# A change to a kernel

A Trainium2 kernel in Tile for eight cores. Each change is traced through the code before it is run; then its result is given, and at the end why.

## The inputs

From the reference program:

~~~python
kernel_name = 'mk_adj_ffn_d1_adj_r2_58db5b'
~~~

The reference program's inputs, by name, type and shape, before any split over the cores:

~~~text
x: bfloat16 [16, 512, 256]
adj: bfloat16 [16, 512, 512]
L0_gnn_W1: bfloat16 [512, 256]
L0_gnn_b1: bfloat16 [512]
L0_gnn_gamma: bfloat16 [512]
L0_gnn_beta: bfloat16 [512]
L0_gnn_W2: bfloat16 [256, 512]
L0_gnn_b2: bfloat16 [256]
L0_ffn_router_w: bfloat16 [256, 4]
L0_ffn_router_b: bfloat16 [4]
L0_ffn_expert_w: bfloat16 [4, 256, 256]
L0_ffn_expert_b: bfloat16 [4, 256]
L0_ffn_out_w: bfloat16 [256, 256]
L0_ffn_out_b: bfloat16 [256]
L0_ffn_norm_w: bfloat16 [256]
~~~

## The kernel

This version passes the check below.

~~~python
import concourse.bass as bass
import concourse.tile as tile
from concourse import mybir
from concourse.replica_groups import get_cc_xor_peer_info
F32 = mybir.dt.float32
BF = mybir.dt.bfloat16
ALU = mybir.AluOpType
ACT = mybir.ActivationFunctionType
AX = mybir.AxisListType
ALL = ("core_a", "core_b", "hbm")
def input_shard_spec():
    return {"x": (ALL, None, None), "adj": (ALL, None, None)}
def kernel(tc, ins, outs):
    nc = tc.nc
    out = outs[0]
    x, adj = ins["x"], ins["adj"]
    v, s, g, pe = nc.vector, nc.scalar, nc.gpsimd, nc.tensor
    with (
        tc.tile_pool(name="const", bufs=1) as cp,
        tc.tile_pool(name="work", bufs=2) as wp,
        tc.tile_pool(name="small", bufs=2) as sp,
        tc.tile_pool(name="unit", bufs=1) as up,
        tc.psum_pool(name="ps", bufs=4) as pp,
    ):
        ring = [0]
        def bank(shape, dt=F32):
            return pp.tile(shape, dt, tag=f"b{ring[0]}", name="b")
        xs, adjs = [], []
        for n in range(2):
            xs.append(cp.tile([128, 4, 256], BF, name=f"x{n}"))
            adjs.append(cp.tile([128, 4, 512], BF, name=f"adj{n}"))
        w1 = cp.tile([128, 4, 256], BF, name="w1")
        w2 = cp.tile([128, 2, 512], BF, name="w2")
        ew = cp.tile([128, 2, 4, 256], BF, name="ew")
        ow = cp.tile([128, 2, 256], BF, name="ow")
        rw = cp.tile([128, 2, 4], BF, name="rw")
        b1c = cp.tile([128, 4], BF, name="b1c")
        ew0 = cp.tile([128, 4, 256], BF, name="ew0")
        gam = cp.tile([128, 512], BF, name="gam")
        bet = cp.tile([128, 512], BF, name="bet")
        b2b = cp.tile([128, 256], BF, name="b2b")
        rbb = cp.tile([128, 4], BF, name="rbb")
        obb = cp.tile([128, 256], BF, name="obb")
        nwb = cp.tile([128, 256], BF, name="nwb")
        def row(name):
            t = ins[name]
            return t[:].rearrange("(o f) -> o f", o=1).partition_broadcast(128)
        s.preload_act_table_set("silu_and_others")
        warm = cp.tile([128, 128], BF, name="warm")
        v.memset(warm[:], 0.0)
        wps = bank([128, 512])
        for _ in range(6):
            pe.matmul(wps[:], lhsT=warm[:, 0:128], rhs=warm[:].unsqueeze(1).to_broadcast([128, 4, 128]), start=True, stop=True)
        adj0 = adj[0].rearrange("(p j) d -> p j d", j=4)
        for jj in range(2):
            nc.sync.dma_start(out=adjs[0][:, 2 * jj:2 * jj + 2, :], in_=adj0[:, 2 * jj:2 * jj + 2, :])
        nc.sync.dma_start(out=xs[0][:], in_=x[0].rearrange("(p j) d -> p j d", j=4))
        nc.sync.dma_start(out=w1[:], in_=ins["L0_gnn_W1"][:, :].rearrange("(a p) d -> p a d", p=128))
        nc.sync.dma_start(out=adjs[1][:], in_=adj[1].rearrange("(p j) d -> p j d", j=4))
        nc.sync.dma_start(out=xs[1][:], in_=x[1].rearrange("(p j) d -> p j d", j=4))
        nc.sync.dma_start(out=w2[:], in_=ins["L0_gnn_W2"][:, :].rearrange("(a p) d -> p a d", p=128))
        nc.sync.dma_start(out=b1c[:], in_=ins["L0_gnn_b1"][:].rearrange("(a p) -> p a", p=128))
        nc.sync.dma_start(out=gam[:], in_=row("L0_gnn_gamma"))
        nc.sync.dma_start(out=bet[:], in_=row("L0_gnn_beta"))
        nc.sync.dma_start(out=b2b[:], in_=row("L0_gnn_b2"))
        rtw = ins["L0_ffn_router_w"]
        exw = ins["L0_ffn_expert_w"]
        nc.sync.dma_start(out=rw[:, 0, :], in_=rtw[0:128, :])
        nc.sync.dma_start(out=rw[0:127, 1, :], in_=rtw[129:256, :])
        nc.sync.dma_start(out=rw[127:128, 1, :], in_=ins["L0_ffn_router_b"][:].rearrange("(o e) -> o e", o=1))
        nc.sync.dma_start(out=rbb[:], in_=rtw[128:129, :].partition_broadcast(128))
        nc.sync.dma_start(out=ew[:, 0, :, :], in_=exw[:, 0:128, :].rearrange("e p h -> p e h"))
        nc.sync.dma_start(out=ew[0:127, 1, :, :], in_=exw[:, 129:256, :].rearrange("e p h -> p e h"))
        nc.sync.dma_start(out=ew[127:128, 1, :, :], in_=ins["L0_ffn_expert_b"][:, :].rearrange("(o e) h -> o e h", o=1))
        nc.sync.dma_start(out=ew0[:], in_=exw[:, 128:129, :].rearrange("e o h -> o e h").partition_broadcast(128))
        nc.sync.dma_start(out=ow[:], in_=ins["L0_ffn_out_w"][:, :].rearrange("(a p) h -> p a h", p=128))
        nc.sync.dma_start(out=obb[:], in_=row("L0_ffn_out_b"))
        nc.sync.dma_start(out=nwb[:], in_=row("L0_ffn_norm_w"))
        xfs = []
        for i in range(4):
            t = cp.tile([128, 2, 258], BF, name=f"xf_{i}")
            v.memset(t[:, :, 256:257], 1.0)
            xfs.append(t)
        ident = cp.tile([128, 128], BF, name="ident")
        g.memset(ident[:], 0.0)
        g.affine_select(
            out=ident[:], in_=ident[:], compare_op=ALU.not_equal, fill=1.0, base=0,
            pattern=[[-1, 128]], channel_multiplier=1,
        )
        ident4 = cp.tile([128, 128, 4], BF, name="ident4")
        for e in range(4):
            g.tensor_copy(out=ident4[:, :, e], in_=ident[:])
        onec = cp.tile([128, 1], BF, name="onec")
        v.memset(onec[:], 1.0)
        mhalf = cp.tile([128, 4], F32, name="mhalf")
        v.memset(mhalf[:], -0.5)
        thr = cp.tile([128, 4, 4], F32, name="thr")
        v.memset(thr[:], 0.0)
        for i in range(4):
            v.memset(thr[:, i, i:i + 1], 1.0)
            if i:
                v.memset(thr[:, i, 0:i], -1.2e-38)
        uid = [0]
        def rsqrt(dst, src, arg, eps, op0=ALU.max, eng=v):
            w = dst.shape[-1]
            uid[0] += 1
            t = sp.tile([128, w], F32, name=f"rsq_t{uid[0]}")
            eng.tensor_scalar(out=t[:], in0=src, scalar1=arg, scalar2=eps, op0=op0, op1=ALU.add)
            return lambda lo, hi: g.tensor_tensor(out=dst[:, lo:hi], in0=t[:, lo:hi], in1=mhalf[:, lo:hi], op=ALU.pow)
        st_ = [dict(), dict()]
        def on(n, f, *args):
            ring[0] = n
            return f(n, *args)
        def hmask(n, j):
            q = st_[n]
            if "hs" not in q:
                q["hs"] = wp.tile([128, 4, 512], BF, name="hs")
            v.tensor_scalar(out=q["hs"][:, j, :], in0=adjs[n][:, j, :], scalar1=0.0, scalar2=None, op0=ALU.not_equal)
        def hflip(n):
            q = st_[n]
            q["ht"] = wp.tile([128, 4, 512], BF, name="ht")
            tps = [bank([128, 2, 512], BF) for _ in range(2)]
            for jj, kk in ((0, 0), (0, 1), (1, 0), (1, 1)):
                for j in (2 * jj, 2 * jj + 1):
                    for k2 in range(2):
                        k = 2 * kk + k2
                        pe.transpose(out=tps[kk][:, k2, j * 128:(j + 1) * 128],
                                     in_=q["hs"][:, j, k * 128:(k + 1) * 128], identity=ident[:])
            s.copy(out=q["ht"][:, 0:2, :], in_=tps[0][:])
            q["tp"] = tps[1]
        def hflip_out(n):
            v.tensor_copy(out=st_[n]["ht"][:, 2:4, :], in_=st_[n]["tp"][:])
        def count(n):
            q = st_[n]
            cps = bank([128, 8])
            for k in range(4):
                for j in range(4):
                    pe.matmul(cps[:, k:k + 1], lhsT=q["hs"][:, j, k * 128:(k + 1) * 128], rhs=onec[:],
                              start=(j == 0), stop=(j == 3))
                pe.matmul(cps[:, 4 + k:5 + k], lhsT=adjs[n][:, 0, k * 128:(k + 1) * 128], rhs=ident[:, 0:1],
                          start=True, stop=True)
            q["cps"] = cps
        def count_out(n):
            q = st_[n]
            cps = q["cps"]
            be = sp.tile([128, 4], F32, name="be")
            wc = sp.tile([128, 4], BF, name="wc")
            v.tensor_scalar(out=be[:], in0=cps[:, 0:4], scalar1=1.0, scalar2=None, op0=ALU.max)
            v.tensor_copy(out=wc[:], in_=cps[:, 4:8])
            v.reciprocal(out=be[:], in_=be[:])
            q.update(be=be, wc=wc)
        def ln1_stats(n, j):
            q = st_[n]
            if j == 0:
                q["st"] = sp.tile([128, 4, 6], F32, name="st_a")
            v.bn_stats(out=q["st"][:, j, :], in_=xs[n][:, j, :])
        def ln1_rs(n):
            q = st_[n]
            mv = q["mv"] = sp.tile([128, 4, 2], F32, name="mv_a")
            q["rs1"] = sp.tile([128, 4], F32, name="rs_a")
            for j in range(4):
                v.bn_aggr(out=mv[:, j, :], in_=q["st"][:, j, :])
            p_ = rsqrt(q["rs1"][:], mv[:, :, 1], 0.0, 1e-5)
            p_(0, 2)
            p_(2, 4)
        def ln1_norm(n, js=(0, 1, 2, 3)):
            q = st_[n]
            if 0 in js:
                q["xl"] = wp.tile([128, 4, 256], BF, name="xln")
            xl = q["xl"]
            for j in js:
                v.tensor_scalar(
                    out=xl[:, j, :], in0=xs[n][:, j, :], scalar1=q["mv"][:, j, 0:1], scalar2=q["rs1"][:, j:j + 1],
                    op0=ALU.subtract, op1=ALU.mult,
                )
        def deg(n):
            q = st_[n]
            dps = bank([128, 4])
            for j in range(4):
                for k in range(4):
                    pe.matmul(dps[:, j:j + 1], lhsT=q["ht"][:, k, j * 128:(j + 1) * 128], rhs=q["wc"][:, k:k + 1],
                              start=(k == 0), stop=(k == 3))
            d0 = sp.tile([128, 4], F32, name="d0")
            v.tensor_scalar(out=d0[:], in0=dps[:], scalar1=1.2e-38, scalar2=None, op0=ALU.max)
            yield
            v.reciprocal(out=d0[:], in_=d0[:])
            yield
            dnc = q["dn"] = sp.tile([128, 4], F32, name="dnc")
            v.scalar_tensor_tensor(out=dnc[:], in0=dps[:], scalar=0.0, in1=d0[:], op0=ALU.is_gt, op1=ALU.mult)
            yield
            dnh = q["dnh"] = sp.tile([128, 4], BF, name="dnh")
            v.tensor_copy(out=dnh[:], in_=dnc[:])
            yield
        def deg_row(n):
            q = st_[n]
            dbp = bank([128, 512])
            for j in range(4):
                pe.matmul(dbp[:, j * 128:(j + 1) * 128], lhsT=q["dnh"][:, j:j + 1].to_broadcast([128, 128]),
                          rhs=ident[:], start=True, stop=True)
            q["db"] = wp.tile([128, 512], BF, name="db")
            s.copy(out=q["db"][:], in_=dbp[:])
        def xbias_cols(n):
            q = st_[n]
            nb = sp.tile([128, 4], F32, name="nb")
            r1 = sp.tile([128, 4], F32, name="r1")
            v.scalar_tensor_tensor(out=nb[:], in0=q["mv"][:, :, 0], scalar=-1.0, in1=q["rs1"][:], op0=ALU.mult,
                                   op1=ALU.mult)
            v.tensor_scalar(out=r1[:], in0=q["rs1"][:], scalar1=1.0, scalar2=None, op0=ALU.add)
            q.update(nb=nb, r1=r1)
        def xbias(n):
            q = st_[n]
            nb, r1 = q["nb"], q["r1"]
            xbt = q["xb"] = wp.tile([128, 4, 256], BF, name="xb")
            for j in range(4):
                s.activation(out=xbt[:, j, :], in_=xs[n][:, j, :], func=ACT.Identity, scale=r1[:, j:j + 1],
                             bias=nb[:, j:j + 1])
                g.tensor_tensor(out=xbt[:, j, :], in0=xbt[:, j, :], in1=b2b[:], op=ALU.add)
        w1t = cp.tile([128, 2, 512], BF, name="w1t")
        w2t = cp.tile([128, 4, 256], BF, name="w2t")
        bWb = cp.tile([128, 256], F32, name="bWb")
        def weights1(_):
            tp = bank([128, 2, 512], BF)
            for d in range(2):
                for a in range(4):
                    pe.transpose(out=tp[:, d, a * 128:(a + 1) * 128], in_=w1[:, a, d * 128:(d + 1) * 128],
                                 identity=ident[:])
            return lambda: s.copy(out=w1t[:], in_=tp[:])
        w2g = cp.tile([128, 2, 512], F32, name="w2g")
        w2b = cp.tile([128, 2, 512], BF, name="w2b")
        sm = cp.tile([128, 2], F32, name="w2sum")
        bw = cp.tile([128, 2], F32, name="w2bw")
        w2c = cp.tile([128, 2, 512], BF, name="w2c")
        bwh = cp.tile([128, 2], BF, name="w2bwh")
        w2junk = cp.tile([128, 512], BF, name="w2junk")
        def w2_gamma(a):
            g.tensor_tensor(out=w2g[:, a, :], in0=w2[:, a, :], in1=gam[:], op=ALU.mult)
        def w2_gamma_sum(a):
            s.activation(out=w2junk[:], in_=w2g[:, a, :], func=ACT.Copy, accum_out=sm[:, a:a + 1])
        def w2_beta(a):
            g.tensor_tensor(out=w2b[:, a, :], in0=w2[:, a, :], in1=bet[:], op=ALU.mult)
        def w2_beta_sum(a):
            s.activation(out=w2junk[:], in_=w2b[:, a, :], func=ACT.Copy, accum_out=bw[:, a:a + 1])
        def w2_mean():
            v.tensor_scalar(out=sm[:], in0=sm[:], scalar1=1.0 / 512, scalar2=None, op0=ALU.mult)
        def w2_center(a):
            v.tensor_scalar(out=w2c[:, a, :], in0=w2g[:, a, :], scalar1=sm[:, a:a + 1], scalar2=512.0 ** 0.5,
                            op0=ALU.subtract, op1=ALU.mult)
        def w2_transpose(_):
            tp2 = bank([128, 4, 256], BF)
            for h in range(4):
                for a in range(2):
                    pe.transpose(out=tp2[:, h, a * 128:(a + 1) * 128], in_=w2c[:, a, h * 128:(h + 1) * 128],
                                 identity=ident[:])
            s.copy(out=w2t[:], in_=tp2[:])
        def bias_row(_):
            bp = bank([128, 256])
            for a in range(2):
                pe.matmul(bp[:, a * 128:(a + 1) * 128], lhsT=bwh[:, a:a + 1].to_broadcast([128, 128]), rhs=ident[:],
                          start=True, stop=True)
            s.copy(out=bWb[:], in_=bp[:])
        def hscale(n, k):
            q = st_[n]
            if k == 0:
                q["hb"] = wp.tile([128, 4, 512], BF, name="hb")
            if k < 2 or (n == 0 and k == 3):
                v.tensor_scalar(out=q["hb"][:, k, :], in0=q["ht"][:, k, :], scalar1=q["be"][:, k:k + 1],
                                scalar2=None, op0=ALU.mult)
            else:
                s.activation(out=q["hb"][:, k, :], in_=q["ht"][:, k, :], func=ACT.Copy, scale=q["be"][:, k:k + 1])
        def gram(n, part):
            q = st_[n]
            if part == 0:
                q["G"] = wp.tile([128, 4, 512], BF, name="G")
            ps_ = bank([128, 512])
            rows = ((0,), (1,), (2, 3))[part]
            o = 0
            for r in rows:
                w = 512 - 128 * r
                for k in range(4):
                    pe.matmul(ps_[:, o:o + w], lhsT=q["ht"][:, k, r * 128:(r + 1) * 128], rhs=q["hb"][:, k, r * 128:],
                              start=(k == 0), stop=(k == 3))
                o += w
            o = 0
            for r in rows:
                w = 512 - 128 * r
                if part == 1:
                    v.tensor_copy(out=q["G"][:, r, r * 128:], in_=ps_[:, o:o + w])
                else:
                    s.copy(out=q["G"][:, r, r * 128:], in_=ps_[:, o:o + w])
                o += w
        def mirror(n):
            G = st_[n]["G"]
            tps = [bank([128, 384], BF) for _ in range(2)]
            for r, i, o in ((1, 0, 0), (2, 0, 128), (3, 1, 0)):
                for c in range(r):
                    pe.transpose(out=tps[i][:, o + c * 128:o + (c + 1) * 128], in_=G[:, c, r * 128:(r + 1) * 128],
                                 identity=ident[:])
            s.copy(out=G[:, 3, 0:384], in_=tps[1][:])
            st_[n]["mir"] = tps[0]
        def mirror_out(n):
            G = st_[n]["G"]
            for r, o in ((1, 0), (2, 128)):
                v.tensor_copy(out=G[:, r, 0:r * 128], in_=st_[n]["mir"][:, o:o + r * 128])
        def conv1_mm(n, ds):
            q = st_[n]
            for d in ds:
                q[f"tps{d}"] = bank([128, 512])
            for j in range(4):
                for d in ds:
                    pe.matmul(q[f"tps{d}"][:], lhsT=q["xl"][:, j, d * 128:(d + 1) * 128], rhs=q["G"][:, j, :],
                              start=(j == 0), stop=(j == 3))
        def conv1_out(n, d):
            if d == 0:
                st_[n]["tt"] = wp.tile([128, 2, 512], BF, name="tt")
            v.tensor_tensor(out=st_[n]["tt"][:, d, :], in0=st_[n][f"tps{d}"][:], in1=st_[n]["db"][:], op=ALU.mult)
        def z(n, h):
            q = st_[n]
            if h == 0:
                q["rt"] = wp.tile([128, 4, 512], BF, name="rt")
                q["sq"] = wp.tile([128, 4, 512], BF, name="sq")
            zp = bank([128, 512])
            for d in range(2):
                pe.matmul(zp[:], lhsT=w1t[:, d, h * 128:(h + 1) * 128], rhs=q["tt"][:, d, :],
                          start=(d == 0), stop=(d == 1))
            s.activation(out=q["rt"][:, h, :], in_=zp[:], func=ACT.Relu, bias=b1c[:, h:h + 1])
        def square(n, h):
            q = st_[n]
            v.tensor_tensor(out=q["sq"][:, h, :], in0=q["rt"][:, h, :], in1=q["rt"][:, h, :], op=ALU.mult)
        def stats(n):
            q = st_[n]
            rt, sq = q["rt"], q["sq"]
            stp = bank([128, 8])
            for src, o in ((rt, 0), (sq, 4)):
                for j in range(4):
                    for h in range(4):
                        pe.matmul(stp[:, o + j:o + j + 1], lhsT=src[:, h, j * 128:(j + 1) * 128], rhs=onec[:],
                                  start=(h == 0), stop=(h == 3))
            m2 = sp.tile([128, 4], F32, name="m2")
            mu2 = sp.tile([128, 4], F32, name="mu2")
            s.activation(out=mu2[:], in_=stp[:, 0:4], func=ACT.Square, scale=512.0 ** -0.5)
            v.tensor_tensor(out=m2[:], in0=stp[:, 4:8], in1=mu2[:], op=ALU.subtract)
            q["rs"] = sp.tile([128, 4], F32, name="rsg")
            q["pow"] = rsqrt(q["rs"][:], m2[:], 0.0, 512e-5)
        def y(n, jj):
            yp = bank([128, 2, 256])
            for j2 in range(2):
                j = 2 * jj + j2
                for h in range(4):
                    pe.matmul(yp[:, j2, :], lhsT=st_[n]["rt"][:, h, j * 128:(j + 1) * 128], rhs=w2t[:, h, :],
                              start=(h == 0), stop=(h == 3))
            st_[n][f"yp{jj}"] = yp
        def y_out(n, jj):
            q = st_[n]
            if jj == 0:
                q["y0"] = wp.tile([128, 4, 256], BF, name="y0")
            for j2 in range(2):
                j = 2 * jj + j2
                v.scalar_tensor_tensor(out=q["y0"][:, j, :], in0=q[f"yp{jj}"][:, j2, :], scalar=q["rs"][:, j:j + 1],
                                       in1=bWb[:], op0=ALU.mult, op1=ALU.add)
        def o2(n, jj):
            q = st_[n]
            op_ = bank([128, 2, 256])
            for j2 in range(2):
                j = 2 * jj + j2
                for k in range(4):
                    pe.matmul(op_[:, j2, :], lhsT=q["G"][:, k, j * 128:(j + 1) * 128], rhs=q["y0"][:, k, :],
                              start=(k == 0), stop=(k == 3))
            q[f"op{jj}"] = op_
        def x2(n, jj):
            q = st_[n]
            xj = wp.tile([128, 2, 256], BF, name=f"x2_{jj}")
            for j2 in range(2):
                j = 2 * jj + j2
                v.scalar_tensor_tensor(out=xj[:, j2, :], in0=q[f"op{jj}"][:, j2, :], scalar=q["dn"][:, j:j + 1],
                                       in1=q["xb"][:, j, :], op0=ALU.mult, op1=ALU.add)
            q.setdefault("x2", []).append(xj)
        class Unit:
            def __init__(self, i, n, chunks):
                self.i, self.n, self.chunks, self.nj = i, n, chunks, len(chunks)
                self.t = f"u{i}"
                self.xf = xfs[i]
                self.shs = []
            def x2(self, j):
                c = self.chunks[j]
                return st_[self.n]["x2"][c // 2][:, c % 2, :]
        def bn(u):
            nj, t = u.nj, u.t
            st = sp.tile([128, nj, 6], F32, name=f"st_b{t}")
            u.mv = sp.tile([128, nj, 2], F32, name=f"mv_b{t}")
            u.rs = sp.tile([128, nj], F32, name=f"rs_b{t}")
            for j in range(nj):
                v.bn_stats(out=st[:, j, :], in_=u.x2(j))
            for j in range(nj):
                v.bn_aggr(out=u.mv[:, j, :], in_=st[:, j, :])
            rsqrt(u.rs[:], u.mv[:, :, 1], 0.0, 1e-5)(0, nj)
        def norm(u):
            for j in range(u.nj):
                v.tensor_scalar(out=u.xf[:, j, 0:256], in0=u.x2(j), scalar1=u.mv[:, j, 0:1], scalar2=u.rs[:, j:j + 1],
                                op0=ALU.subtract, op1=ALU.mult)
                yield
        def xo(u):
            u.xo = up.tile([128, u.nj, 256], BF, name=f"xo{u.t}")
            for j in range(u.nj):
                g.tensor_tensor(out=u.xo[:, j, :], in0=u.xf[:, j, 0:256], in1=obb[:], op=ALU.add)
        def flip(n, u):
            nj = u.nj
            tp = bank([128, 2, nj * 128], BF)
            u.xt = up.tile([128, 2, nj * 128], BF, name=f"xt{u.t}")
            for j in range(nj):
                for d in range(2):
                    pe.transpose(out=tp[:, d, j * 128:(j + 1) * 128], in_=u.xf[:, j, d * 129:d * 129 + 128],
                                 identity=ident[:])
            s.copy(out=u.xt[:], in_=tp[:])
        def logits(n, u):
            nj, t = u.nj, u.t
            lp = bank([128, nj, 4])
            for j in range(nj):
                for d in range(2):
                    for hl in range(2):
                        pe.matmul(lp[:, j, :], lhsT=u.xt[:, d, j * 128:(j + 1) * 128],
                                  rhs=rw2[:, d, 4 * hl:4 * hl + 4],
                                  start=(d == 0 and hl == 0), stop=(d == 1 and hl == 1))
            u.L = sp.tile([128, nj, 4], F32, name=f"L{t}")
            v.tensor_copy(out=u.L[:], in_=lp[:])
        def expert(n, u, j, half=None):
            if half != 1:
                u.shs.append(up.tile([128, 4, 256], BF, name=f"sh{u.t}{j}"))
            sh = u.shs[j]
            for ee in range(2) if half is None else (half,):
                ep = bank([128, 2, 256])
                for d in range(2):
                    pe.matmul(ep[:], lhsT=u.xt[:, d, j * 128:(j + 1) * 128], rhs=ew[:, d, 2 * ee:2 * ee + 2, :],
                              start=(d == 0), stop=(d == 1))
                s.activation(out=sh[:, 2 * ee:2 * ee + 2, :], in_=ep[:], func=ACT.Silu)
        def top2(u):
            nj, t, L = u.nj, u.t, u.L
            D = sp.tile([128, nj, 4, 4], F32, name=f"D{t}")
            v.tensor_tensor(out=D[:], in0=L[:].unsqueeze(2).to_broadcast([128, nj, 4, 4]),
                            in1=L[:].unsqueeze(3).to_broadcast([128, nj, 4, 4]), op=ALU.subtract)
            yield
            v.tensor_tensor(out=D[:], in0=D[:], in1=thr[:].unsqueeze(1).to_broadcast([128, nj, 4, 4]), op=ALU.is_gt)
            yield
            rank = sp.tile([128, nj, 4], F32, name=f"rank{t}")
            v.tensor_reduce(out=rank[:], in_=D[:], axis=AX.X, op=ALU.add)
            yield
            sl = sp.tile([128, nj, 4], F32, name=f"sl{t}")
            S = sp.tile([128, nj], F32, name=f"S{t}")
            for j in range(nj):
                v.scalar_tensor_tensor(out=sl[:, j], in0=rank[:, j], scalar=1.5, in1=L[:, j], op0=ALU.is_lt,
                                       op1=ALU.mult, accum_out=S[:, j:j + 1])
            yield
            u.th = sp.tile([128, nj, 4], F32, name=f"th{t}")
            v.scalar_tensor_tensor(out=u.th[:], in0=S[:].unsqueeze(2).to_broadcast([128, nj, 4]), scalar=-0.5,
                                   in1=L[:], op0=ALU.mult, op1=ALU.add)
            u.sel = sp.tile([128, nj, 4], F32, name=f"sel{t}")
            v.tensor_scalar(out=u.sel[:], in0=rank[:], scalar1=1.5, scalar2=None, op0=ALU.is_lt)
        def tanh(u):
            s.activation(out=u.th[:], in_=u.th[:], func=ACT.Tanh)
        def diag(u):
            nj, t = u.nj, u.t
            mk = sp.tile([128, nj, 4], BF, name=f"mk{t}")
            v.scalar_tensor_tensor(out=mk[:], in0=u.th[:], scalar=1.0, in1=u.sel[:], op0=ALU.add, op1=ALU.mult)
            u.dg = up.tile([128, nj, 128, 4], BF, name=f"dg{t}")
            for j in range(nj):
                (g if j and u.i == 1 else v).tensor_tensor(out=u.dg[:, j], in0=ident4[:],
                                in1=mk[:, j, :].unsqueeze(1).to_broadcast([128, 128, 4]), op=ALU.mult)
                yield
        def mix(n, p):
            u, nj = p.u, p.nj
            cbp = bank([128, 2, nj * 128])
            for jo, j in enumerate(p.js):
                for hh in range(2):
                    for e in range(4):
                        pe.matmul(cbp[:, hh, jo * 128:(jo + 1) * 128], lhsT=u.shs[j][:, e, hh * 128:(hh + 1) * 128],
                                  rhs=u.dg[:, j, :, e], start=(e == 0), stop=(e == 3))
            p.cb = up.tile([128, 2, nj * 128], BF, name=f"cb{p.i}")
            if p.i < 5:
                s.activation(out=p.cb[:], in_=cbp[:], func=ACT.Copy, scale=0.5)
            else:
                v.tensor_scalar(out=p.cb[:], in0=cbp[:], scalar1=0.5, scalar2=None, op0=ALU.mult)
        def project(n, p):
            u, nj, js = p.u, p.nj, p.js
            fp = p.fp = bank([128, nj, 256])
            pe.matmul(fp[:], lhsT=ident[:], rhs=u.xo[:, js[0]:js[-1] + 1, :], start=True, stop=False)
            for jo in range(nj):
                for hh in range(2):
                    pe.matmul(fp[:, jo, :], lhsT=p.cb[:, hh, jo * 128:(jo + 1) * 128], rhs=ow[:, hh, :],
                              start=False, stop=(hh == 1 and jo == nj - 1))
            ys = up.tile([128, 256], BF, name=f"ys{p.i}")
            ss = sp.tile([128, nj], F32, name=f"ss{p.i}")
            for jo in range(nj):
                s.activation(out=ys[:], in_=fp[:, jo, :], func=ACT.Square, accum_out=ss[:, jo:jo + 1])
            p.ss = ss
        def rms(p):
            p.ri = sp.tile([128, p.nj], F32, name=f"ri{p.i}")
            rsqrt(p.ri[:], p.ss[:], 1.0 / 256, 1e-6, op0=ALU.mult, eng=g if p.i < 4 else v)(0, p.nj)
        def result0(p):
            yn = up.tile([128, p.nj, 256], BF, name=f"yn{p.i}")
            for jo, j in enumerate(p.js):
                v.scalar_tensor_tensor(out=yn[:, jo, :], in0=p.fp[:, jo, :], scalar=p.ri[:, jo:jo + 1], in1=nwb[:],
                                       op0=ALU.mult, op1=ALU.mult)
                yield
            for jo, j in enumerate(p.js):
                (g if jo == 0 else v).tensor_tensor(out=ress[p.i][:, jo, :], in0=yn[:, jo, :], in1=p.u.x2(j), op=ALU.add)
                yield
        def scaled(p):
            p.yn = up.tile([128, p.nj, 256], BF, name=f"yn{p.i}")
            for jo in range(p.nj):
                v.tensor_tensor(out=p.yn[:, jo, :], in0=p.fp[:, jo, :], in1=nwb[:], op=ALU.mult)
                yield
        def result(p):
            for jo, j in enumerate(p.js):
                v.scalar_tensor_tensor(out=ress[p.i][:, jo, :], in0=p.yn[:, jo, :], scalar=p.ri[:, jo:jo + 1],
                                       in1=p.u.x2(j), op0=ALU.mult, op1=ALU.add)
                yield
        def weave(*gens):
            gens = list(gens)
            while gens:
                for q in list(gens):
                    if next(q, gens) is gens:
                        gens.remove(q)
        class Piece:
            def __init__(self, i, u, js):
                self.i, self.u, self.js, self.nj = i, u, js, len(js)
        rw2 = cp.tile([128, 2, 8], BF, name="rw2")
        def weights4():
            rwf = cp.tile([128, 2, 4], F32, name="rwf")
            g.tensor_copy(out=rwf[:], in_=rw[:])
            g.tensor_tensor(out=rwf[:, 0, :], in0=rwf[:, 0, :], in1=rbb[:], op=ALU.subtract)
            g.tensor_tensor(out=rwf[0:127, 1, :], in0=rwf[0:127, 1, :], in1=rbb[0:127, :], op=ALU.subtract)
            g.tensor_copy(out=rw2[:, :, 0:4], in_=rwf[:])
            g.tensor_tensor(out=rw2[:, :, 4:8], in0=rwf[:], in1=rw2[:, :, 0:4], op=ALU.subtract)
        def weights5(es):
            for e in es:
                g.tensor_tensor(out=ew[:, 0, e, :], in0=ew[:, 0, e, :], in1=ew0[:, e, :], op=ALU.subtract)
                g.tensor_tensor(out=ew[0:127, 1, e, :], in0=ew[0:127, 1, e, :], in1=ew0[0:127, e, :], op=ALU.subtract)
        pieces = [(0, 0, 2), (0, 2, 2), (1, 0, 1), (1, 1, 1), (1, 2, 1), (1, 3, 1)]
        ress = [cp.tile([128, k, 256], BF, name=f"res{i}") for i, (_, _, k) in enumerate(pieces)]
        recvs = [cp.tile([128, 7, k * 256], BF, name=f"recv{i}") for i, (_, _, k) in enumerate(pieces)]
        units = [Unit(i, i // 2, (2 * (i % 2), 2 * (i % 2) + 1)) for i in range(4)]
        ps = [Piece(i, units[u], js) for i, (u, js) in enumerate([(0, (0, 1)), (1, (0, 1)), (2, (0,)), (2, (1,)), (3, (0,)), (3, (1,))])]
        Pool, SP = mybir.EngineType.Pool, mybir.EngineType.SP
        with tc.collective(replica_groups=[list(range(8))], shared_outs=[r_[:] for r_ in recvs], sems=7) as cc:
            byrank = out[:, :, :].rearrange("(q n) (p j) d -> p n q (j d)", n=2, j=4)
            def send(i):
                n, c0, k = pieces[i]
                src = ress[i][:].rearrange("p j d -> p (j d)")
                cols = slice(256 * c0, 256 * (c0 + k))
                for arm in tc.SwitchCoreId([Pool, SP], n=512):
                    r = arm.logical % 8
                    if r == 0:
                        nc.sync.dma_start(out=byrank[:, n, 0, cols], in_=src)
                        inc = 0
                        for q in range(1, 8):
                            inc += get_cc_xor_peer_info(arm.logical % 128 + q, q, node_id_4=arm.node_id_4).peer_dma_mask.bit_count()
                        if i == 0:
                            cc.wait_entry_barrier(synchronizes=[r_[:] for r_ in recvs])
                        cc.wait_inc(cc.sems[i], inc, acquire=[recvs[i][:]])
                        nc.sync.dma_start(out=byrank[:, n, 1:8, cols], in_=recvs[i][:])
                    else:
                        info = get_cc_xor_peer_info(arm.logical % 128, r, node_id_4=arm.node_id_4)
                        cc.remote_dma(
                            recvs[i][:, r - 1, :], src, remote_sem=cc.sems[i],
                            pid=info.peer_pid, routing_id=info.peer_routing_id, dma_engine_mask=info.peer_dma_mask,
                            local_sem=cc.sems[6],
                        )
                        if i == len(pieces) - 1:
                            cc.wait_inc(cc.sems[6], len(pieces) * info.peer_dma_mask.bit_count(),
                                        acquire_for_writing=[r_[:] for r_ in ress], block_collective=True)
            def steps():
                u0, u1, u2, u3 = units
                p0, p1, p2, p3, p4, p5 = ps
                for j in range(4):
                    hmask(0, j)
                on(0, hflip)
                ln1_stats(0, 0)
                ln1_stats(0, 1)
                hflip_out(0)
                on(0, count)
                count_out(0)
                w1_out = on(1, weights1)
                for k in range(4):
                    hscale(0, k)
                w1_out()
                dg_ = on(0, deg)
                next(dg_)
                hmask(1, 0)
                hmask(1, 1)
                next(dg_)
                hmask(1, 2)
                hmask(1, 3)
                next(dg_)
                ln1_stats(0, 2)
                next(dg_)
                on(0, gram, 0)
                on(0, gram, 1)
                on(0, gram, 2)
                ln1_stats(0, 3)
                ln1_rs(0)
                on(1, hflip)
                hflip_out(1)
                on(0, mirror)
                on(1, count)
                w2_gamma(0)
                w2_gamma(1)
                ln1_norm(0, (0,))
                mirror_out(0)
                ln1_norm(0, (1, 2, 3))
                count_out(1)
                xbias_cols(0)
                on(0, deg_row)
                for k in range(4):
                    hscale(1, k)
                w2_gamma_sum(0)
                w2_gamma_sum(1)
                on(0, conv1_mm, (0, 1))
                conv1_out(0, 0)
                dg_ = on(1, deg)
                next(dg_)
                w2_beta(0)
                w2_beta(1)
                weights4()
                weights5((0, 1))
                ln1_stats(1, 0)
                next(dg_)
                conv1_out(0, 1)
                next(dg_)
                ln1_stats(1, 1)
                next(dg_)
                on(1, gram, 0)
                w2_mean()
                w2_center(0)
                on(0, z, 0)
                square(0, 0)
                w2_center(1)
                on(0, z, 1)
                square(0, 1)
                ln1_stats(1, 2)
                on(0, z, 2)
                square(0, 2)
                ln1_stats(1, 3)
                on(0, z, 3)
                square(0, 3)
                w2_beta_sum(0)
                on(1, gram, 1)
                on(1, gram, 2)
                ln1_rs(1)
                on(1, w2_transpose)
                on(0, stats)
                st_[0]["pow"](0, 2)
                st_[0]["pow"](2, 4)
                w2_beta_sum(1)
                on(1, mirror)
                mirror_out(1)
                ln1_norm(1)
                xbias_cols(1)
                on(1, deg_row)
                v.tensor_copy(out=bwh[:], in_=bw[:])
                on(0, y, 0)
                on(0, y, 1)
                on(1, bias_row)
                xbias(0)
                weights5((2,))
                on(0, y_out, 0)
                on(0, y_out, 1)
                on(1, conv1_mm, (0,))
                conv1_out(1, 0)
                on(1, conv1_mm, (1,))
                conv1_out(1, 1)
                on(0, o2, 0)
                x2(0, 0)
                bn(u0)
                on(1, z, 0)
                square(1, 0)
                on(1, z, 1)
                square(1, 1)
                on(1, z, 2)
                square(1, 2)
                on(1, z, 3)
                weights5((3,))
                weave(norm(u0))
                square(1, 3)
                on(0, o2, 1)
                on(0, flip, u0)
                x2(0, 1)
                on(1, stats)
                st_[1]["pow"](0, 2)
                bn(u1)
                st_[1]["pow"](2, 4)
                on(0, logits, u0)
                on(1, y, 0)
                xbias(1)
                y_out(1, 0)
                on(1, y, 1)
                weave(norm(u1))
                y_out(1, 1)
                xo(u0)
                xo(u1)
                on(0, expert, u0, 0)
                weave(top2(u0))
                on(0, flip, u1)
                on(0, expert, u0, 1)
                tanh(u0)
                weave(diag(u0))
                on(1, o2, 0)
                on(0, logits, u1)
                x2(1, 0)
                bn(u2)
                on(1, o2, 1)
                weave(top2(u1))
                weave(norm(u2))
                on(0, mix, p0)
                on(0, expert, u1, 0)
                tanh(u1)
                weave(diag(u1))
                on(0, project, p0)
                rms(p0)
                x2(1, 1)
                on(0, expert, u1, 1)
                on(1, flip, u2)
                bn(u3)
                r0 = result0(p0)
                next(r0)
                on(1, mix, p1)
                on(0, logits, u2)
                on(0, expert, u2, 0)
                t2 = top2(u2)
                f3 = norm(u3)
                for q in (t2, r0, t2, f3, r0, t2, f3, r0):
                    next(q)
                weave(t2)
                weave(r0)
                xo(u2)
                send(0)
                tanh(u2)
                on(1, project, p1)
                rms(p1)
                on(0, flip, u3)
                on(0, expert, u2, 1)
                xo(u3)
                weave(diag(u2))
                weave(scaled(p1))
                weave(result(p1))
                send(1)
                on(0, mix, p2)
                on(1, logits, u3)
                on(1, expert, u3, 0, 0)
                on(0, mix, p3)
                on(0, project, p2)
                rms(p2)
                on(1, expert, u3, 0, 1)
                t3 = top2(u3)
                for _ in range(4):
                    next(t3)
                weave(scaled(p2))
                weave(t3)
                tanh(u3)
                on(0, project, p3)
                rms(p3)
                d3 = diag(u3)
                next(d3)
                weave(result(p2))
                send(2)
                weave(d3)
                on(1, expert, u3, 1)
                weave(scaled(p3))
                on(1, mix, p4)
                weave(result(p3))
                on(0, mix, p5)
                send(3)
                on(1, project, p4)
                on(0, project, p5)
                weave(scaled(p4))
                rms(p4)
                weave(scaled(p5))
                rms(p5)
                weave(result(p4))
                send(4)
                weave(result(p5))
                send(5)
            E = mybir.EngineType
            with tc.manual_schedule(engines={E.DVE, E.Pool, E.PE, E.Activation}):
                steps()
~~~

## The check

Each version is built for the chip and then run in the instruction-level simulator with its race detector on. The run must end, and the outputs must be finite and agree with the reference within bounds. A version can fail by a data race, a semaphore race, a deadlock, NaN or inf, wrong values, a read of memory that it has not written, or a refusal by the build. The simulator fills memory that was never written with NaN and refuses most reads of bytes that still belong to an earlier tile. Tile gives a tile its slot at its first write; tiles of one tag take their slots in the order in which the code first writes them, while other ready work may be reordered; a deadlock over slots is found when the kernel is built.

## Change 1, to the kernel above

~~~diff
--- before.py
+++ after.py
@@ -474,10 +474,7 @@
                         pe.matmul(cbp[:, hh, jo * 128:(jo + 1) * 128], lhsT=u.shs[j][:, e, hh * 128:(hh + 1) * 128],
                                   rhs=u.dg[:, j, :, e], start=(e == 0), stop=(e == 3))
             p.cb = up.tile([128, 2, nj * 128], BF, name=f"cb{p.i}")
-            if p.i < 5:
-                s.activation(out=p.cb[:], in_=cbp[:], func=ACT.Copy, scale=0.5)
-            else:
-                v.tensor_scalar(out=p.cb[:], in0=cbp[:], scalar1=0.5, scalar2=None, op0=ALU.mult)
+            s.activation(out=p.cb[:], in_=cbp[:], func=ACT.Copy, scale=0.5)
         def project(n, p):
             u, nj, js = p.u, p.nj, p.js
             fp = p.fp = bank([128, nj, 256])
@@ -510,7 +507,7 @@
                 yield
         def result(p):
             for jo, j in enumerate(p.js):
-                v.scalar_tensor_tensor(out=ress[p.i][:, jo, :], in0=p.yn[:, jo, :], scalar=p.ri[:, jo:jo + 1],
+                (g if p.i == 2 else v).scalar_tensor_tensor(out=ress[p.i][:, jo, :], in0=p.yn[:, jo, :], scalar=p.ri[:, jo:jo + 1],
                                        in1=p.u.x2(j), op0=ALU.mult, op1=ALU.add)
                 yield
         def weave(*gens):
@@ -730,18 +727,18 @@
                     next(q)
                 weave(t2)
                 weave(r0)
+                send(0)
                 xo(u2)
-                send(0)
                 tanh(u2)
                 on(1, project, p1)
                 rms(p1)
                 on(0, flip, u3)
                 on(0, expert, u2, 1)
-                xo(u3)
                 weave(diag(u2))
                 weave(scaled(p1))
                 weave(result(p1))
                 send(1)
+                xo(u3)
                 on(0, mix, p2)
                 on(1, logits, u3)
                 on(1, expert, u3, 0, 0)
@@ -756,12 +753,10 @@
                 weave(t3)
                 tanh(u3)
                 on(0, project, p3)
-                rms(p3)
-                d3 = diag(u3)
-                next(d3)
+                weave(diag(u3))
                 weave(result(p2))
                 send(2)
-                weave(d3)
+                rms(p3)
                 on(1, expert, u3, 1)
                 weave(scaled(p3))
                 on(1, mix, p4)
@@ -770,10 +765,10 @@
                 send(3)
                 on(1, project, p4)
                 on(0, project, p5)
+                rms(p4)
                 weave(scaled(p4))
-                rms(p4)
+                rms(p5)
                 weave(scaled(p5))
-                rms(p5)
                 weave(result(p4))
                 send(4)
                 weave(result(p5))
~~~

### Trace

1. Hunks in order.
 - `mix`: piece 5's copy of `cbp` (tag b0) to `cb5` goes from VectorE to ScalarE.
 - `result`: for `p.i == 2` the `scalar_tensor_tensor` into `ress[2]` goes from VectorE to GpSimd.
 - `send(0)` now precedes `xo(u2)`; `xo(u3)` now follows `send(1)`.
 - `diag(u3)` runs whole before `result(p2)`; `rms(p3)` now follows `send(2)`.
 - `rms(p4)` and `rms(p5)` each precede the matching `scaled`.

2. `mix` for piece 5. `cbp` is `[128, 2, 128]` F32, 1024 bytes, one bank. ScalarE may read PSUM and `cb5` is BF in SBUF. Pieces 0 to 4 use the same operation, and Copy with scale 0.5 gives the same number as multiplying by 0.5. Does the new ScalarE order form a cycle? At the end it runs the Silu of `expert(u3,1)`, the `cb4` copy, the `cb5` copy, then the Squares of `project` p4 and p5. The `cb5` copy needs only mix p5's matmuls, which come before both projects in PE order. Nothing later is awaited.

3. Slots of tag b0 near the end, first writes in order: mix p2, mix p3, project p2, project p3, mix p5, project p5. With 4 buffers, mix p5 takes mix p2's slot, freed by the `cb2` copy. Project p5 takes mix p3's slot, freed by the `cb3` copy. Both copies sit earlier on ScalarE. Tag b1 sees logits u3, the u3 experts, mix p4 and project p4, in the old order. Allocation order is intact.

4. GpSimd `result(p2)`. Does it touch PSUM? `in0=p.yn[:, jo, :]` is SBUF, written by `scaled(p2)` on VectorE from `p.fp`; the scalar is `p.ri`, F32 `[128, 1]`; `in1` is `x2_0` for chunk 0, BF in SBUF; out is `ress[2]`, SBUF. No operand is in PSUM, so the ban on GpSimd and PSUM is kept. `js=(0,)`, so one instruction is issued.

5. Is the fused two-op form legal on GpSimd? The kernel already runs `tensor_scalar` there with a multiply and an add (`rms`, `eng=g`) and plain `tensor_tensor`. The printed code has no `scalar_tensor_tensor` on GpSimd, and the Trainium skill does not say whether that form is allowed. This stays a residual doubt, with nothing printed against it.

6. Data for step 4. `ri2` is written by the pow in `rms(p2)`, also on GpSimd, and read by the next GpSimd work. The Trainium skill's GPSIMD page warns that consecutive Pool instructions are no barrier between cores; here each core reads the partitions it wrote itself, and Tile also tracks the read after write. `yn2` comes from `weave(scaled(p2))`, before `result(p2)`. `send(2)` reads `ress[2]` through a tracked access, so its DMA waits for the GpSimd write.

7. `send(0)` before `xo(u2)`. On core 0 `cc.wait_inc(cc.sems[0], inc, ...)` may hold Pool until seven peers have sent piece 0. Do those peers need anything from core 0 after that wait? A peer's arm holds `cc.remote_dma` from `ress[0]`; its only completion wait is at `i == 5`, on its own `sems[6]`. So the wait ends without core 0's `xo(u2)`. `ress[0]` itself is complete: `weave(r0)` is before the send. `xo2` is first read by `project(p2)`, later in the code.

8. `xo(u3)` after `send(1)`. It reads `xfs[3]`, finished by `f3`, whose two columns are stepped before `send(0)`: the tuple `(t2, r0, t2, f3, r0, t2, f3, r0)` contains f3 twice. Its first reader is `project(p4)`. No other unit writes `xfs[3]`.

9. `diag(u3)`: for `u.i == 3` the engine is always VectorE, and both `dg` columns precede `mix(p4)` and `mix(p5)`. `th` is ready from `tanh(u3)`. `sel` comes from the end of `top2`, drained by `weave(t3)`.

10. `rms(p3)` after `send(2)`: it needs `ss3` from `project(p3)` and gives `ri3`, first read in `result(p3)`, which still follows. On core 0 it waits behind the receive of piece 2, again independent of it. The `uid` order of p3, p4, p5 is unchanged and names are unique.

11. `rms(p4)` before `scaled(p4)`: it reads `ss4`, written by the ScalarE Square in `project`. `scaled` reads `fp4`, same bank as Square; Tile serialises two engines on one bank. `result(p4)` comes after both. Piece 5 is alike.

12. Semaphore counts: sends stay in order 0 to 5, one `remote_dma` per piece per peer, so `inc` and `len(pieces) * ...bit_count()` still match. No wait was removed.

13. No fault was found. The riskiest new access is the GpSimd write of `ress[2]`, closed for memory by its all-SBUF operands and for order by `send(2)` after `weave(result(p2))`. The only remaining doubt is the builder's acceptance of that instruction on GpSimd. A pass is forecast.

Verdict before the run: it passes the check (chance of passing: 77 in 100).

### Result

The version was refused by the build.

~~~text
ValueError: I-2562: Engine Pool is invalid for TensorScalarPtr instruction. Must be DVE. A scalar_tensor_tensor runs only on the Vector engine (DVE), and the compiler refuses the program. Use nc.vector.scalar_tensor_tensor
~~~

## Trying a fix

The message refuses `TensorScalarPtr` on engine Pool and names `scalar_tensor_tensor` as running only on the Vector engine. In `result`, `(g if p.i == 2 else v).scalar_tensor_tensor` picks `nc.gpsimd` for piece 2; `js=(0,)` makes that one instruction. This changed line sets the refusal off. Step 5 left the form open as a doubt and did not find the fault. Every other printed `scalar_tensor_tensor` is issued from `v`. A repair that keeps the moved work on GpSimd has to compute `yn * ri + x2` there in forms it accepts. The kernel already issues `tensor_tensor` there, with a broadcast operand in `diag` for unit 1 and with mixed F32 and BF operands in `weights4`. Two of them keep the moved work on GpSimd, and writing the product over `p.yn` needs no new tile.

~~~diff
--- before.py
+++ after.py
@@ -508,6 +508,11 @@
         def result(p):
             for jo, j in enumerate(p.js):
-                (g if p.i == 2 else v).scalar_tensor_tensor(out=ress[p.i][:, jo, :], in0=p.yn[:, jo, :], scalar=p.ri[:, jo:jo + 1],
-                                       in1=p.u.x2(j), op0=ALU.mult, op1=ALU.add)
+                if p.i == 2:
+                    g.tensor_tensor(out=p.yn[:, jo, :], in0=p.yn[:, jo, :],
+                                    in1=p.ri[:, jo:jo + 1].to_broadcast([128, 256]), op=ALU.mult)
+                    g.tensor_tensor(out=ress[p.i][:, jo, :], in0=p.yn[:, jo, :], in1=p.u.x2(j), op=ALU.add)
+                else:
+                    v.scalar_tensor_tensor(out=ress[p.i][:, jo, :], in0=p.yn[:, jo, :], scalar=p.ri[:, jo:jo + 1],
+                                           in1=p.u.x2(j), op0=ALU.mult, op1=ALU.add)
                 yield
         def weave(*gens):
~~~

Piece 2 now uses only `tensor_tensor` on GpSimd, with all operands in SBUF, so the refusal should go. Tile orders the in-place product, the add and `send(2)`, and nothing else reads `yn2`. No tile or count is added. The product gets one extra BF rounding, as `yn` does in `result0`, which should stay within bounds. The moved sends and `rms` calls keep producers before consumers, so a hidden second fault is the smaller risk. Chance of passing: 88 in 100.

The patched version passed the check.

The run confirms that the build accepts two `tensor_tensor` calls on GpSimd for piece 2 and that the outputs stay within bounds; the patched version was not run on a chip. The patch cures the fault for the check and keeps the moved work on GpSimd. It gives up the fused form and adds one BF rounding of the product. Issuing the fused form from `v` is another mend, which would give up that move.

## Why change 1 failed

The rule comes from the message: a `scalar_tensor_tensor` is accepted on the Vector engine alone, wherever its operands lie. Before the change `result` issued it from `v` for every piece, which protected these lines. The patched version shows that the other edits of the change do not make the build refuse.

On a chip. The build refuses this version, so no program exists and nothing reaches a chip.

The trace in hindsight. Step 5 put the right question, "Is the fused two-op form legal on GpSimd?", and left it as "a residual doubt, with nothing printed against it". It leaned on `tensor_scalar` with `eng=g` and plain `tensor_tensor`, which are different instructions: neither combines a per-partition scalar with a second tensor in two operations. Step 13 then ranked the doubt below a pass.

The printed code held a hint. GpSimd is given `tensor_tensor`, `tensor_scalar`, `tensor_copy`, `memset` and `affine_select`, but before the change all `scalar_tensor_tensor` calls use `v`. In `result0` the fused step is on `v` while the plain add may go to `g`. That is no proof, but it should have made refusal the leading risk. The patched version follows that pattern: it splits the step into plain forms that GpSimd already runs.

Step 7 also has a false premise, though its conclusion stands: it says `cc.wait_inc(cc.sems[0], inc, ...)` "may hold Pool". By default it executes nothing and holds no engine; later accesses of `recvs[0]` on that core wait. Step 10's wait "behind the receive of piece 2" falls with it.

To carry over. When a change moves an instruction to another engine, check that this very instruction is allowed there, apart from whether its operands are; `tensor_scalar` and `tensor_tensor` running on GpSimd say nothing for `scalar_tensor_tensor`, which the build accepts only on the Vector engine.
